# A change to a kernel

A Trainium2 kernel in raw Bass. Each change is traced through the code before it is run; then its result is given, and at the end why.

## The inputs

The reference program's inputs, by name, type and shape:

~~~text
x: float32 [32, 32, 512]
condB_thresholds: float32 [32]
condB_deltas: float32 [32]
condB_zeropoints: float32 [32]
itok_B_0_23: int32 [32]
L0_attn_in_proj_w: float32 [18560, 512]
L0_attn_conv_w: float32 [10240, 1, 4]
L0_attn_conv_b: float32 [10240]
L0_attn_dt_bias: float32 [128]
L0_attn_A_log: float32 [128]
L0_attn_D: float32 [128]
L0_attn_norm_w: float32 [8192]
L0_attn_out_w: float32 [512, 8192]
L0_cond2_W: float32 [512, 512]
L0_cond2_b: float32 [512]
L0_cond2_lora_As: float32 [32, 512, 16]
L0_cond2_lora_Bs: float32 [32, 16, 512]
L0_ffn_c1_w: float32 [16, 512]
L0_ffn_c2_w: float32 [1792, 16]
L0_ffn_w1: float32 [1792, 512]
L0_ffn_w2t: float32 [1792, 512]
~~~

## The kernel

This version passes the check below. Parts that the changes do not touch are left out, as marked.

~~~python
from contextlib import ExitStack
import concourse.bass as bass
from concourse import mybir
F32 = mybir.dt.float32
BF16 = mybir.dt.bfloat16
I32 = mybir.dt.int32
F32R = mybir.dt.float32r
ALU = mybir.AluOpType
ACT = mybir.ActivationFunctionType
AX = mybir.AxisListType
P = 128
B, L, HID = 32, 32, 512
TOK = B * L
TILES = TOK // P
HALF = TOK // 2
HT = TILES // 2
NB = P // L
K = HID // P
H, HP, NST, GROUPS, CK = 128, 64, 128, 8, 4
# ... lines 20 to 22 left out
SLOTS = CTILES // GROUPS
HEADS = 2
EPS = 1e-5
LEVELS = 32
NTH = 32
STEPS = NTH - 1
# ... lines 29 to 42 stand in the diff
BC_PAR = 2 * HID
WBC = 2 * HID + 2 * (CK + 1)
RING = 4
AHEAD = 2
PAIRS = SLOTS // 2
# ... lines 48 to 54 stand in the diff
        def sem(name):
            return ctx.enter_context(nc.semaphore(name))
        def wait(eng, s, value):
            if not isinstance(value, int) or value > 0:
                eng.wait_ge(s, value)
        ident = sb("ident", [P, P])
        neg_ident = sb("neg_ident", [P, P])
        ident16 = sb("ident16", [P, P], BF16)
        same_seq = sb("same_seq", [P, P])
        upto = sb("upto", [P, P])
        above = sb("above", [P, P])
        eye_pos = sb("eye_pos", [P, L])
        future = sb("future", [P, L])
# ... lines 68 to 74 stand in the diff
        xl = sb("xl", [P, K, TOK], F32R)
# ... lines 76 to 92 stand in the diff
        tmin = mx("tmin", [P, 1])
        twork = mx("twork", [P, 2, NTH])
        wdt = mx("wdt", [P, K * H])
        wdh, wdl = mx("wdh", [P, K * H], F32R), mx("wdl", [P, K * H], F32R)
        bias_dt = mx("bias_dt", [P, H])
        exp_a = mx("exp_a", [P, H])
# ... lines 99 to 130 left out
        w1h, w1l = sb("w1h", [P, K, FF], F32R), sb("w1l", [P, K, FF], F32R)
        eq = sb("eq", [P, NCH, FC // BLK, BLK], BF16)
        bmax, best = sb("bmax", [P, FC // BLK]), sb("best", [P, FC // BLK])
        c2s = sb("c2s", [RANK, FF])
# ... lines 135 to 150 stand in the diff
        pX, pG, pT, pY = ps["X"], ps["G"], ps["T"], ps["Y"]
        pO = [ps[f"O{j}"] for j in range(HT)]
        tab_in, x_in, x_again, acc_in, dt_in = sem("tab_in"), sem("x_in"), sem("x_again"), sem("acc_in"), sem("dt_in")
        const_ones, const_sel, const_done, const_dve = (
            sem("const_ones"), sem("const_sel"), sem("const_done"), sem("const_dve"))
        absx_done, sorted_done, mask_done, mask_free, mask_used, cell_done = (
            sem("absx_done"), sem("sorted_done"), sem("mask_done"), sem("mask_free"), sem("mask_used"), sem("cell_done"))
        dve_chain, act_chain = sem("dve_chain"), sem("act_chain")
        q_done, xh_done, xl_done = sem("q_done"), sem("xh_done"), sem("xl_done")
        dtp_done, dtz_done, act_dt, cum_mm, dts_done, cum_done = (
            sem("dtp_done"), sem("dtz_done"), sem("act_dt"), sem("cum_mm"), sem("dts_done"), sem("cum_done"))
        wdh_done, wdl_done = sem("wdh_done"), sem("wdl_done")
        raw_in = [sem(f"raw_in{i}") for i in range(2)]
        wo_in = [sem(f"wo_in{i}") for i in range(RING)]
        bd_in = sem("bd_in")
        wbc_in = sem("wbc_in")
        wh_done, wl_done, woh_done, wol_done, wbh_done, wbl_done = (
            sem("wh_done"), sem("wl_done"), sem("woh_done"), sem("wol_done"), sem("wbh_done"), sem("wbl_done"))
        bc_proj, x_proj, g_proj = sem("bc_proj"), sem("x_proj"), sem("g_proj")
        t_done, y_done, d_done, o_done = sem("t_done"), sem("y_done"), sem("d_done"), sem("o_done")
        cb_mm, v_done = sem("cb_mm"), sem("v_done")
        xt_done, xs_done, gate_done, gh_done = sem("xt_done"), sem("xs_done"), sem("gate_done"), sem("gh_done")
        gsq_done, exp_done, bc_act, tap_done = sem("gsq_done"), sem("exp_done"), sem("bc_act"), sem("tap_done")
        conv_step, conv_done = sem("conv_step"), sem("conv_done")
        bc_tap, bc_step, bc_conv = sem("bc_tap"), sem("bc_step"), sem("bc_conv")
        grp_done, m1_done, ddt_done, sco_done = sem("grp_done"), sem("m1_done"), sem("ddt_done"), sem("sco_done")
# ... lines 177 to 187 stand in the diff
            sem("f_hl"), sem("f_o"), sem("f_out"), sem("f_st"))
        block = ctx.enter_context(nc.Block())
        def run_groups(eng, body):
            body(0, 0)
            with eng.Fori(1, GROUPS - 1) as g:
# ... lines 193 to 198 left out
        def weights_at_rest(eng):
            for r in range(AHEAD):
                eng.wait_ge(raw_in[r], 16 * (2 * CTILES // 2 + 1))
                eng.wait_ge(wo_in[r], 16 * (2 * CTILES // RING + 1))
            eng.wait_ge(wbc_in, 16 * (2 * GROUPS + 1))
        def is_at(g, value):
            return isinstance(g, int) and g == value
        def seqs(ap):
            return ap.rearrange("p (b t) -> p b t", t=L)
# ... lines 208 to 213 left out
        def _(sp):
            for i, t in enumerate((th, deltas, zps)):
                sp.dma_start(tabs[:, i, 0:NTH], t.partition_broadcast(P)).then_inc(tab_in, 16)
            xi = masks[1].rearrange("p (k t) -> p k t", k=K)
            sp.dma_start(xi, x_cols[:, :, 0:HALF]).then_inc(x_in, 16)
            sp.dma_start(wdt[:, :], w_dt).then_inc(dt_in, 16)
            sp.dma_start(bias_dt[:, :], dt_bias.partition_broadcast(P)).then_inc(dt_in, 16)
            sp.dma_start(exp_a[:, :], a_log.partition_broadcast(P)).then_inc(dt_in, 16)
            sp.dma_start(wbc[:, :], w_bc[0]).then_inc(wbc_in, 16)
            for n in range(AHEAD):
# ... lines 224 to 231 stand in the diff
                if half == 2:
                    return
                d = g - half * GROUPS
                for s in range(SLOTS):
# ... lines 236 to 246 left out
                    if is_at(g, 0) and s == 2:
                        sp.wait_ge(xl_done, 1)
                        sp.dma_start(xi, x_cols[:, :, HALF:TOK]).then_inc(x_in, 16)
                    if finish and s == 0:
                        sp.wait_ge(mask_used, STEPS)
                        sp.dma_start(xi, x_cols[:, :, HALF:TOK]).then_inc(x_again, 16)
# ... lines 253 to 258 stand in the diff
                        for q in range(NB):
                            rows = slice(q * L, (q + 1) * L)
                            sp.dma_start(bd[rows, q, :], sco[rows, :]).then_inc(bd_in, 16)
            run_groups(sp, group)
# ... lines 263 to 270 stand in the diff
                if i >= 2:
                    sp.wait_ge(sl_done, i - 1)
                src = w1[:, i, :] if i < K else w2v[:, i - K, :]
                sp.dma_start(stage[:, i % 2, :], src).then_inc(stage_in[i % 2], 16)
            with sp.Fori(0, TILES) as t:
                sp.wait_ge(f_out, t + 1)
                sp.dma_start(out[t], acc[:, t, :]).then_inc(f_st, 16)
            sp.wait_ge(f_st, 16 * TILES)
        @block.gpsimd
# ... lines 280 to 288 stand in the diff
            def select(dst, src, op, fill, base, pattern, cm, step):
                if step:
                    pool.wait_ge(const_sel, step)
                nc.gpsimd.affine_select(out=dst, in_=src, compare_op=op, fill=fill, base=base,
                                        pattern=pattern, channel_multiplier=cm).then_inc(const_sel, 1)
            o_, s_, u_, a_, i_ = [t[:, :].rearrange("p (q i) -> p q i", q=NB)
                                  for t in (ones, same_seq, upto, above, ident)]
            select(s_, o_, ALU.is_ge, 0.0, 0, [[-L, NB], [0, L]], 1, 0)
            select(s_, s_, ALU.is_ge, 0.0, L - 1, [[L, NB], [0, L]], -1, 1)
# ... lines 298 to 303 stand in the diff
            nc.gpsimd.memset(bd[:, :, :], 0.0).then_inc(const_done, 1)
            def root(g):
                pool.wait_ge(var_read, g)
                nc.gpsimd.tensor_tensor(r4[:, :], v4[:, :], half_neg[:, :], ALU.pow).then_inc(r_done, 1)
            def group(g, half, quant=False, finish=False):
                for s in range(SLOTS if half < 2 else 1):
                    n = g * SLOTS + s
                    if s % 2 == 0 and half < 2:
# ... lines 312 to 315 left out
                        nc.gpsimd.tensor_tensor(
# ... lines 317 to 319 left out
                            ALU.mult).then_inc(m1_done, 1)
# ... lines 321 to 325 left out
                    src = gsq[:, :]
                    if s == 1:
                        wait(pool, v_done, g)
                        nc.gpsimd.tensor_tensor(gacc[:, :], src, ones[:, 0:1].broadcast_to([P, HALF]),
                                                ALU.mult).then_inc(gacc_done, 1)
                    else:
                        pool.wait_ge(gacc_done, n - 1)
# ... lines 333 to 338 stand in the diff
            def three(dst, terms, start=True, stop=True):
                for i, (sh, sl, mh, ml) in enumerate(terms):
                    pe.matmul(dst, sh, mh, start=(start and i == 0), stop=False)
                    pe.matmul(dst, sh, ml, start=False, stop=False)
                    mm = pe.matmul(dst, sl, mh, start=False, stop=(stop and i == len(terms) - 1))
                return mm
            def project(dst, hi, lo, half):
                tok = slice(half * HALF, (half + 1) * HALF)
                return three(dst[:, :], [(hi[:, k * P:(k + 1) * P], lo[:, k * P:(k + 1) * P],
                                          xh[:, k, tok], xl[:, k, tok]) for k in range(K)])
            def dt_projection(half):
                pe.wait_ge(wdl_done, 1)
                for j in range(HT):
                    at = (half * HT + j) * P
                    mm = three(pT[:, j * H:(j + 1) * H],
                               [(xh[:, k, at:at + P], xl[:, k, at:at + P], wdh[:, k * H:(k + 1) * H],
                                 wdl[:, k * H:(k + 1) * H]) for k in range(K)])
                mm.then_inc(dtp_done, 1)
            def running_sums(half):
                pe.wait_ge(dts_done, half + 1)
                pe.wait_ge(const_sel, 5)
                for j in range(HT):
                    mm = pe.matmul(pT[:, j * H:(j + 1) * H], upto[:, :], m1[:, :, :, :].rearrange(
                        "p j e i -> p (j e i)")[:, j * H:(j + 1) * H], start=True, stop=True)
                mm.then_inc(cum_mm, 1)
            def group(g, half, quant=False, finish=False):
                first = is_at(g, 0)
# ... lines 366 to 368 left out
                for s in range(SLOTS if half < 2 else 2):
# ... lines 370 to 396 left out
                    def turn_x():
                        pe.wait_ge(xs_done, n)
                        pe.wait_ge(exp_done, g * PAIRS + (s - 1) // 2 + 1 if s else g * PAIRS)
                        for j in range(HT):
                            mm = pe.transpose(pT[:, j * P:(j + 1) * P], xs[:, b1, j * P:(j + 1) * P], ident[:, :])
                        mm.then_inc(t_done, 1)
                    def y_products():
# ... lines 404 to 410 left out
                        for j in range(HT):
                            for e in range(HEADS):
                                at = (j * PH + e0 + e) * L
                                mm = pe.matmul(pY[e * HP:(e + 1) * HP, j * P:(j + 1) * P],
# ... lines 415 to 417 left out
                    def decay_sums():
# ... lines 419 to 421 left out
                        for j in range(HT):
                            dst = pT[:, j * PH * L:(j + 1) * PH * L]
# ... lines 424 to 428 left out
                            mm = pe.matmul(dst, ident16[:, :],
# ... lines 430 to 432 left out
                    def out_products():
# ... lines 434 to 438 left out
                        for j in range(HT):
                            at = slice(j * P, (j + 1) * P)
                            mm = three(pO[j][:, :], [(gh[:, b0, at], gl[:, b0, at], woh[:, b0, :], wol[:, b0, :])],
                                       start=(c == 0), stop=(c == SLOTS - 1))
                        mm.then_inc(o_done, 1)
                    def score_products():
                        pe.wait_ge(bc_act, 2 * (g + 1))
                        wait(pe, y2_done, SLOTS * g)
                        for j in range(HT):
                            mm = pe.matmul(pY[:, j * P:(j + 1) * P], bct[:, 0, j * P:(j + 1) * P],
                                           bct[:, 1, j * P:(j + 1) * P], start=True, stop=True)
                        mm.then_inc(cb_mm, 1)
                    def square_sums():
# ... lines 452 to 454 left out
                        for j in range(HT):
                            mm = pe.matmul(pG[:, j:j + 1], gacc[:, j * P:(j + 1) * P], ones[:, 0:1],
# ... lines 457 to 484 left out
                    else:
# ... lines 486 to 492 left out
                            out_products()
                        if own:
                            y_products()
                        if s == 1 and not first:
# ... lines 497 to 540 stand in the diff
                for i, bank in enumerate((pX, pG)):
                    at = slice(c * FC + i * FW, c * FC + (i + 1) * FW)
                    mm = pe.matmul(bank[:, 0:FW], vt[:, :], c2s[:, at], start=True, stop=True)
                mm.then_inc(f_i, 1)
            def neurons(n, c):
                wait(pe, f_sel, n)
                for i, bank in enumerate((pT, pY)):
                    at = slice(c * FC + i * FW, c * FC + (i + 1) * FW)
                    mm = three(bank[:, 0:FW], [(uh[:, k, :], ul[:, k, :], w1h[:, k, at], w1l[:, k, at])
                                               for k in range(K)])
                mm.then_inc(f_h, 1)
            def turn_h(n, c):
                pe.wait_ge(f_sel, n + 1)
                wait(pe, f_hl, n)
                for m in range(FT):
                    bank = (pO[1], pO[2])[m // 4]
                    mm = pe.transpose(bank[:, (m % 4) * P:(m % 4 + 1) * P], hsel[:, c, m * P:(m + 1) * P],
                                      ident[:, :])
                mm.then_inc(f_tr, 1)
            def ffn_out(n, c, t):
# ... lines 561 to 563 left out
                mm = three(pO[3][:, :], [(hth[:, m, :], htl[:, m, :], w2h[:, c * FT + m, :], w2l[:, c * FT + m, :])
# ... lines 565 to 594 left out
        def _(act):
            act.wait_ge(sorted_done, 1)
            act.wait_ge(x_in, 16)
            nc.scalar.activation(absx, masks[1], ACT.Abs).then_inc(absx_done, 1)
            act.wait_ge(absx_done, 1)
            def mask(step, b):
                act.wait_ge(mask_free, step + 1)
                nc.scalar.activation(masks[b], absx, ACT.Relu,
                                     bias=tneg[:, bass.ds(step + 1, 1)]).then_inc(mask_done, 1)
# ... lines 604 to 607 left out
            def high_part(dst, src):
                return nc.scalar.activation(dst, src, ACT.Copy)
            act.wait_ge(dt_in, 48)
            high_part(wdh[:, :], wdt[:, :]).then_inc(wdh_done, 1)
            act.wait_ge(wbc_in, 16)
            high_part(wbh[:, :], wbc[:, 0:2 * HID]).then_inc(wbh_done, 1)
# ... lines 614 to 619 stand in the diff
            def dt_functions(half):
                act.wait_ge(dtz_done, 2 * half + 1)
                nc.scalar.activation(ef, zf, ACT.Abs).then_inc(act_dt, 1)
                act.wait_ge(act_dt, 3 * half + 2)
# ... lines 624 to 626 left out
            def group(g, half, quant=False, finish=False):
                first = is_at(g, 0)
                for s in range(SLOTS if half < 2 else 1):
# ... lines 630 to 633 left out
                    def take_turned_x():
                        act.wait_ge(t_done, n)
                        nc.scalar.copy(xt[:, b1, :, :].rearrange("p j c -> p (j c)"), pT[:, :]).then_inc(xt_done, 1)
# ... lines 637 to 642 left out
                    if s == 0:
                        def bc_first_tap(i):
                            act.wait_ge(bc_proj, 2 * g + 1 + i)
                            wait(act, xs_done, SLOTS * g)
                            at = BC_PAR + i * (CK + 1) + CK - 1
# ... lines 648 to 653 left out
                        if own:
                            bc_first_tap(1)
                            for i in range(2):
                                act.wait_ge(bc_conv, 2 * g + 1 + i)
                                bias = wbc[:, BC_PAR + i * (CK + 1) + CK:BC_PAR + (i + 1) * (CK + 1)]
# ... lines 659 to 676 left out
                    if own and s == SLOTS - 1:
                        act.wait_ge(wbc_in, 16 * (g + 2))
                        high_part(wbh[:, :], wbc[:, 0:2 * HID]).then_inc(wbh_done, 1)
                    if own:
                        act.wait_ge(conv_done, n + 1)
                        nc.scalar.activation(xs[:, b0, :], xc[:, b0, :], ACT.Silu,
                                             bias=wo[:, s % RING, P_CB:P_CB + 1]).then_inc(xs_done, 1)
# ... lines 684 to 686 left out
                        nc.scalar.activation(gate[:, b0, :], pG[:, :], ACT.Silu).then_inc(gate_done, 1)
                    if own and s % 2 == 0:
                        act.wait_ge(d_done, g * PAIRS + s // 2 + 1)
                        nc.scalar.activation(dec[:, :, :, :].rearrange("p j e i -> p (j e i)"),
                                             pT[:, :], ACT.Exp).then_inc(exp_done, 1)
# ... lines 692 to 697 left out
                    if first and s == 4:
                        act.wait_ge(x_in, 32)
                        nc.scalar.activation(absx, masks[1], ACT.Abs).then_inc(absx_done, 1)
                    if lag1:
                        act.wait_ge(g_done, n)
                        nc.scalar.activation(gh[:, b1, :], gg[:, b1, :], ACT.Copy).then_inc(gh_done, 1)
# ... lines 704 to 739 stand in the diff
            def tile_input(t):
                wait(act, f_h, NCH * t)
                at = bass.ds(t * P, P)
                nc.scalar.activation(uh[:, :, :], xh[:, :, at].bitcast(F32), ACT.Copy)
                nc.scalar.activation(ul[:, :, :], xl[:, :, at].bitcast(F32), ACT.Copy).then_inc(f_ut, 1)
            def turned_high(count):
                act.wait_ge(f_tr, count)
                dst = hth[:, :, :].rearrange("p m c -> p (m c)")
                high_part(dst[:, 0:4 * P], pO[1][:, :])
                high_part(dst[:, 4 * P:FT * P], pO[2][:, 0:(FT - 4) * P]).then_inc(f_hh, 1)
# ... lines 750 to 755 stand in the diff
                router_input(t + 1)
                turned_high(NCH * t)
                turned_high(NCH * t + 1)
                tile_input(t + 1)
            for n in range(NCH * (TILES - 1), NCH * TILES + 1):
                turned_high(n)
        @block.vector
        def _(dve):
            chain = [0]
            def link(ins):
                chain[0] += 1
                ins.then_inc(dve_chain, 1)
                dve.wait_ge(dve_chain, chain[0])
            def low_part(dst, src, hi):
                return nc.vector.tensor_tensor(dst, src, hi.bitcast(F32), ALU.subtract)
# ... lines 771 to 787 left out
            def select(values, part, b, mask):
                return nc.vector.copy_predicated(values, mask.bitcast(I32), cell[:, b, part:part + 1].broadcast_to([P, QN]))
            start_selection()
            nc.vector.tensor_copy(cell[:, 0, :], tabs[:, 1:3, 1]).then_inc(mask_free, 2)
            def front_step(step, b):
# ... lines 793 to 798 left out
                select(zsel, 1, b, masks[b]).then_inc(mask_free, 1)
# ... lines 800 to 817 left out
            low_part(wdl[:, :], wdt[:, :], wdh[:, :]).then_inc(wdl_done, 1)
            dve.wait_ge(wbh_done, 1)
            low_part(wbl[:, :], wbc[:, 0:2 * HID], wbh[:, :]).then_inc(wbl_done, 1)
            dve.wait_ge(wh_done, 1)
            low_part(wl_[:, 0, :], wraw[:, 0, :], wh[:, 0, :]).then_inc(wl_done, 1)
            dve.wait_ge(x_again, 16)
            quantise(masks[0], masks[1], absx, dsel, zsel).then_inc(q_done, 8)
# ... lines 825 to 830 stand in the diff
            link(nc.vector.tensor_reduce(future[:, :], above[:, :].rearrange("p (q i) -> p i q", q=NB), AX.X, ALU.add))
            nc.vector.tensor_scalar(future16[:, :], future[:, :], MASKED, None, ALU.mult).then_inc(const_dve, 2)
            dve.wait_ge(const_dve, 3)
            dve.wait_ge(acc_in, 16)
            zf, ef, uf, lf, wf = dt_work()
            def dt_values(half):
# ... lines 837 to 839 left out
                nc.vector.tensor_tensor(th_(zf), th_(pT[:, :]), bias_dt[:, :].unsqueeze(1).broadcast_to([P, HT, H]),
                                        ALU.add).then_inc(dtz_done, 1)
                dve.wait_ge(act_dt, 3 * half + 3)
                nc.vector.tensor_scalar(uf, ef, 1.0, None, ALU.add).then_inc(dtz_done, 1)
# ... lines 844 to 860 left out
            def taps(src, dst, w, s_step, step, done):
                src, d = seqs(src), seqs(dst)
                for k in range(1, CK):
                    if k > 1:
                        dve.wait_ge(s_step, step + k - 1)
                    ins = nc.vector.scalar_tensor_tensor(out=d[:, :, k:], in0=src[:, :, :L - k],
# ... lines 867 to 871 left out
            def group(g, half, quant=False, finish=False):
                first = is_at(g, 0)
# ... lines 874 to 894 left out
                def scale_and_add():
# ... lines 896 to 899 left out
                    for j in range(HT):
                        a = acc[:, prev_half * HT + j, :]
                        ins = nc.vector.scalar_tensor_tensor(out=a, in0=pO[j][:, :], scalar=r4[:, j:j + 1], in1=a,
# ... lines 903 to 912 left out
                for s in range(SLOTS):
# ... lines 914 to 981 left out
                    if selecting:
                        select(zsel, 1, place, masks[place % 2]).then_inc(mask_used, 1)
                    if finish:
                        k, w = piece(s)
                        if s == 0:
                            dve.wait_ge(x_again, 32)
                            dve.wait_ge(mask_used, STEPS + 1)
                        p4 = [a.rearrange("p (k t) -> p k t", k=K)[:, k, w] for a in (masks[0], masks[1], absx, dsel, zsel)]
# ... lines 990 to 995 stand in the diff
                        ins = low_part(xl[:, k, at], p4[0], xh[:, k, at])
# ... lines 997 to 1038 stand in the diff
                iv = [b_[:, 0:FW].rearrange("p (n k) -> p n k", k=BLK) for b_ in (pX, pG)]
                e_ = eq[:, c, :, :]
                for i in range(2):
                    ins = nc.vector.tensor_reduce(bmax[:, i * HBK:(i + 1) * HBK], iv[i], AX.X, ALU.max)
                ins.then_inc(f_max, 1)
                dve.wait_ge(f_max, 2 * n + 1)
                for i in range(2):
                    ins = nc.vector.tensor_tensor(
# ... lines 1047 to 1050 left out
                nc.vector.tensor_tensor(e_, e_, rev[:, :, :], ALU.mult).then_inc(f_eq, 1)
# ... lines 1052 to 1056 left out
            def take_chosen(n, c):
# ... lines 1058 to 1060 left out
                for i in range(2):
                    ins = nc.vector.scalar_tensor_tensor(
# ... lines 1063 to 1065 left out
            def turned_low(count):
                dve.wait_ge(f_hh, count)
                dst, hi = (a[:, :, :].rearrange("p m c -> p (m c)") for a in (htl, hth))
                low_part(dst[:, 0:4 * P], pO[1][:, :], hi[:, 0:4 * P])
                low_part(dst[:, 4 * P:FT * P], pO[2][:, 0:(FT - 4) * P], hi[:, 4 * P:FT * P]).then_inc(f_hl, 1)
            def add_up(t, tile):
                dve.wait_ge(f_o, t)
                a = acc[:, tile, :].rearrange("p a n -> p (a n)")
                nc.vector.tensor_tensor(a, pO[3][:, :], a, ALU.add).then_inc(f_out, 1)
            def ffn_tile(t, first=False, last=False):
                n = NCH * t
                if first:
                    choose(0, 0)
                else:
# ... lines 1080 to 1085 stand in the diff
                if not last:
                    choose(n + 2, 0)
                take_chosen(n + 1, 1)
            ffn_tile(0, first=True)
            with dve.Fori(1, TILES - 1) as t:
                ffn_tile(t)
            ffn_tile(TILES - 1, last=True)
# ... lines 1093 to 1099 stand in the diff
    def tiles(w):
        m = w.shape[0] // P
        return w.reshape(m, P, K, P).transpose(0, 3, 2, 1).reshape(m, P, K * P)
    def again(a, n):
        return np.concatenate([a, a[:n]], axis=0)
    x = i["x"].reshape(TOK, HID)
# ... lines 1106 to 1114 left out
    return {
# ... lines 1116 to 1119 left out
        "zps": np.ascontiguousarray(i["condB_zeropoints"][::-1]),
        "itok": i["itok_B_0_23"],
        "w_raw": again(np.concatenate([tiles(x_), tiles(g_)], axis=2), AHEAD),
        "w_out": again(np.concatenate([ow, cwt[:CTILES], cbt[:CTILES], dd, nw], axis=2), AHEAD),
        "w_bc": again(np.concatenate([tiles(b_), tiles(c_), cwt[CTILES:nb], cbt[CTILES:nb], cwt[nb:], cbt[nb:]],
                                     axis=2), 1),
# ... lines 1126 to 1133 stand in the diff
        "c2": np.ascontiguousarray(i["L0_ffn_c2_w"].T),
        "w1": cols(i["L0_ffn_w1"]),
        "w2t": np.ascontiguousarray(i["L0_ffn_w2t"].reshape(NCH * FT, P, HID).transpose(1, 0, 2)).reshape(P, NCH * FT * HID),
    }
def kernel(**inputs):
    import numpy as np
# ... lines 1140 to 1152 left out
~~~

## The check

Each version is built for the chip and then run in the instruction-level simulator with its race detector on. The run must end, and the outputs must be finite and agree with the reference within bounds. A version can fail by a data race, a semaphore race, a deadlock, NaN or inf, wrong values, a read of memory that it has not written, or a refusal by the build. The simulator fills memory that was never written with NaN and refuses most reads of bytes that still belong to an earlier tile.

## Change 1, to the kernel above

~~~diff
--- before.py
+++ after.py
@@ -29,14 +29,16 @@
 TABLE = NTH + 1
 ROUND = 12582912.0
 MASKED = -1e30
-LORA = 32 * 16
+ADAPTERS = 32
 LORA_SCALE = 2.0
 FF, BLK, RANK = 1792, 32, 16
 NCH = 2
 FC = FF // NCH
 FT = FC // P
 FW = FC // 2
-SEQ_HALF = HALF // L
+SEQS = P // RANK
+LQ = B // SEQS
+LW = SEQS * L
 PAR = HID
 P_CW, P_CB, P_D, P_NW = PAR, PAR + CK, PAR + CK + 1, PAR + CK + 2
 WO = PAR + CK + 3
@@ -48,7 +50,7 @@
 PH = 2 * HEADS
 QSLOTS = (1, 3, 4, 5, 6)
 def build(nc, x_rows, x_cols, th, deltas, zps, itok, w_raw, w_out, w_bc, w_dt, dt_bias, a_log,
-          lora_a, lora_b, w2, b2, c1, c2, w1, w2t, out):
+          lora, lora_row, w2, b2, c1, c2, w1, w2t, out):
     with ExitStack() as ctx:
         def sb(name, shape, dt=F32):
             return ctx.enter_context(nc.sbuf_tensor(name, shape, dt))
@@ -68,7 +70,7 @@
         future16 = sb("future16", [P, L], BF16)
         ones = sb("ones", [P, P])
         half_neg = sb("half_neg", [P, HT])
-        slot_first = sb("slot_first", [P, K])
+        own_seq = sb("own_seq", [P, SEQS, L])
         rev = sb("rev", [P, FC // BLK, BLK], BF16)
         acc = sb("acc", [P, TILES, HID])
         xh = sb("xh", [P, K, TOK], F32R)
@@ -76,17 +78,29 @@
         c1s = sb("c1s", [P, K, RANK])
         c1h, c1l = sb("c1h", [P, K, RANK], F32R), sb("c1l", [P, K, RANK], F32R)
         bl = sb("bl", [P, K])
-        idx_i = sb("idx_i", [P, B], I32)
-        idx_f = sb("idx_f", [P, B])
-        pick = sb("pick", [P, K, B])
-        tmpb = sb("tmpb", [P, B])
+        idx_i = sb("idx_i", [P, LQ], I32)
+        idx_row = sb("idx_row", [P, 1], I32)
+        idx_f = sb("idx_f", [P, LQ])
+        idx_f32 = sb("idx_f32", [P, 1])
+        idx_at = sb("idx_at", [P, LQ], I32)
+        QN = K * HALF
+        selection = ExitStack()
+        absx, dsel, zsel, mask0 = (selection.enter_context(nc.sbuf_tensor(n, [P, QN], F32))[:, :]
+                                   for n in ("absx", "dsel", "zsel", "mask0"))
+        masks = [mask0, acc[:, HT:TILES, :].rearrange("p t n -> p (t n)")]
+        selection.close()
+        weights = ExitStack()
+        wlh, wll = (weights.enter_context(nc.sbuf_tensor(n, [P, K, HID], F32R)) for n in ("wlh", "wll"))
+        raw = ExitStack()
+        wl = raw.enter_context(nc.sbuf_tensor("wl", [P, K, HID], F32))
+        raw.close()
+        lg = weights.enter_context(nc.sbuf_tensor("lg", [P, LQ, 2 * HID], F32))
+        weights.close()
+        w2l = sb("w2l", [P, NCH * FT, HID], F32R)
+        uh, ul = sb("uh", [P, K, P], F32R), sb("ul", [P, K, P], F32R)
         mixer = ExitStack()
         def mx(name, shape, dt=F32):
             return mixer.enter_context(nc.sbuf_tensor(name, shape, dt))
-        QN = K * HALF
-        absx, dsel, zsel = mx("absx", [P, QN]), mx("dsel", [P, QN]), mx("zsel", [P, QN])
-        masks = [mx("mask0", [P, QN])[:, :], acc[:, HT:TILES, :].rearrange("p t n -> p (t n)")]
-        absx, dsel, zsel = absx[:, :], dsel[:, :], zsel[:, :]
         tabs = mx("tabs", [P, 3, TABLE])
         cell = mx("cell", [P, len(QSLOTS), 2])
         tneg = mx("tneg", [P, TABLE])
@@ -135,16 +149,14 @@
         vT = sb("vT", [RANK, TOK])
         vt = sb("vt", [RANK, P])
         linear = ExitStack()
-        x1T = linear.enter_context(nc.sbuf_tensor("x1T", [P, K, TOK], F32))
-        la, lb, wl = (linear.enter_context(nc.sbuf_tensor(n, [P, K, HID], F32)) for n in ("la", "lb", "wl"))
-        hm = linear.enter_context(nc.sbuf_tensor("hm", [P, K, HALF], F32))
+        lah, lal = (linear.enter_context(nc.sbuf_tensor(n, [P, LQ, K, P], F32R)) for n in ("lah", "lal"))
+        hm = linear.enter_context(nc.sbuf_tensor("hm", [P, LQ, LW], F32))
         linear.close()
-        w2h, w2l = sb("w2h", [P, NCH * FT, HID], F32R), sb("w2l", [P, NCH * FT, HID], F32R)
-        uh, ul = sb("uh", [P, K, P], F32R), sb("ul", [P, K, P], F32R)
+        w2h = sb("w2h", [P, NCH * FT, HID], F32R)
+        hsel = sb("hsel", [P, NCH, FC])
         staging = ExitStack()
         stage = staging.enter_context(nc.sbuf_tensor("stage", [P, 2, FF], F32))
         staging.close()
-        hsel = sb("hsel", [P, NCH, FC])
         hth, htl = sb("hth", [P, FT, P], F32R), sb("htl", [P, FT, P], F32R)
         ps = {n: ctx.enter_context(nc.psum_tensor("ps_" + n, [P, 512], F32))
               for n in ("X", "G", "T", "Y", "O0", "O1", "O2", "O3")}
@@ -177,11 +189,13 @@
         y2_done, g_done, gl_done, cb_done = sem("y2_done"), sem("g_done"), sem("gl_done"), sem("cb_done")
         var_read, evac_done = sem("var_read"), sem("evac_done")
         gacc_done, r_done = sem("gacc_done"), sem("r_done")
-        small_in, lin_in, c2_in = sem("small_in"), sem("lin_in"), sem("c2_in")
+        small_in, lin_in, lora_in, c2_in = sem("small_in"), sem("lin_in"), sem("lora_in"), sem("c2_in")
+        idx_done, wlh_done, wll_done = sem("idx_done"), sem("wlh_done"), sem("wll_done")
         stage_in = [sem(f"stage_in{i}") for i in range(2)]
         sh_done, sl_done = sem("sh_done"), sem("sl_done")
-        e_t, e_tc, e_h, e_hm, e_u, e_uh, e_ul, e_v, e_vc = (
-            sem("e_t"), sem("e_tc"), sem("e_h"), sem("e_hm"), sem("e_u"), sem("e_uh"), sem("e_ul"),
+        e_la, e_lah, e_lal = sem("e_la"), sem("e_lah"), sem("e_lal")
+        e_t, e_th, e_tl, e_h, e_hm, e_u, e_uh, e_ul, e_v, e_vc = (
+            sem("e_t"), sem("e_th"), sem("e_tl"), sem("e_h"), sem("e_hm"), sem("e_u"), sem("e_uh"), sem("e_ul"),
             sem("e_v"), sem("e_vc"))
         f_vt, f_ut, f_i, f_h, f_max, f_eq, f_sel, f_tr, f_hh, f_hl, f_o, f_out, f_st = (
             sem("f_vt"), sem("f_ut"), sem("f_i"), sem("f_h"), sem("f_max"), sem("f_eq"), sem("f_sel"), sem("f_tr"), sem("f_hh"),
@@ -224,8 +238,11 @@
                 sp.dma_start(wraw[:, n, :], w_raw[n]).then_inc(raw_in[n], 16)
                 sp.dma_start(wo[:, n, :], w_out[n]).then_inc(wo_in[n], 16)
             sp.dma_start(acc[:, 0:HT, :], x_rows[:, 0:HT, :]).then_inc(acc_in, 16)
-            for dst, src in ((c1s[:, :, :], c1), (bl[:, :], b2), (idx_i[:, :], itok.partition_broadcast(P))):
+            for dst, src in ((c1s[:, :, :], c1), (bl[:, :], b2), (idx_row[:, :], lora_row)):
                 sp.dma_start(dst, src).then_inc(small_in, 16)
+            for q in range(LQ):
+                sp.dma_start(idx_i[:, q:q + 1],
+                             itok[q * SEQS:(q + 1) * SEQS].unsqueeze(1).broadcast_to([SEQS, RANK])).then_inc(small_in, 16)
             sp.wait_ge(mask_used, 1)
             sp.dma_start(xi, x_cols[:, :, 0:HALF]).then_inc(x_again, 16)
             def group(g, half, quant=False, finish=False):
@@ -253,6 +270,8 @@
                     if is_at(g, GROUPS) and s == 0:
                         sp.wait_ge(q_done, 16)
                         sp.dma_start(acc[:, HT:TILES, :], x_rows[:, HT:TILES, :]).then_inc(acc_in, 16)
+                        sp.wait_ge(xl_done, 2)
+                        sp.dma_start(wl[:, :, :], w2).then_inc(lin_in, 16)
                     if s % 2 == 0:
                         sp.wait_ge(sco_done, g * PAIRS + s // 2 + 1)
                         wait(sp, y_done, n)
@@ -263,8 +282,6 @@
             sp.wait_ge(evac_done, 2 * GROUPS)
             sp.wait_ge(gsq_done, 2 * CTILES)
             weights_at_rest(sp)
-            for dst, src in ((la, lora_a), (wl, w2), (lb, lora_b)):
-                sp.dma_start(dst[:, :, :], src).then_inc(lin_in, 16)
             sp.dma_start(c2s[:, :], c2).then_inc(c2_in, 16)
             w2v = w2t.rearrange("p (c n) -> p c n", n=FF)
             for i in range(2 * K):
@@ -280,9 +297,6 @@
         def _(pool):
             nc.gpsimd.memset(ones[:, :], 1.0).then_inc(const_ones, 1)
             nc.gpsimd.memset(half_neg[:, :], -0.5).then_inc(const_ones, 1)
-            for k in range(K):
-                nc.gpsimd.iota(slot_first[:, k:k + 1], pattern=[[0, 1]], base=P * k, channel_multiplier=1,
-                               allow_small_or_imprecise_dtypes=True).then_inc(const_ones, 1)
             nc.gpsimd.iota(rev[:, :, :], pattern=[[0, FC // BLK], [-1, BLK]], base=BLK, channel_multiplier=0,
                            allow_small_or_imprecise_dtypes=True).then_inc(const_ones, 1)
             pool.wait_ge(const_ones, 1)
@@ -298,6 +312,10 @@
             select(u_, s_, ALU.is_ge, 0.0, 0, [[L, NB], [1, L]], -1, 2)
             select(i_, o_, ALU.is_equal, 0.0, 0, [[L, NB], [1, L]], -1, 3)
             select(a_, s_, ALU.is_gt, 0.0, 0, [[-L, NB], [-1, L]], 1, 4)
+            select(own_seq[:, :, :], ones[:, 0:1].unsqueeze(2).broadcast_to([P, SEQS, L]), ALU.is_ge, 0.0, 0,
+                   [[-RANK, SEQS], [0, L]], 1, 5)
+            select(own_seq[:, :, :], own_seq[:, :, :], ALU.is_ge, 0.0, RANK - 1,
+                   [[RANK, SEQS], [0, L]], -1, 6)
             pool.wait_ge(const_sel, 5)
             nc.gpsimd.tensor_scalar(neg_ident[:, :], ident[:, :], -1.0, None, ALU.mult).then_inc(const_done, 1)
             nc.gpsimd.tensor_copy(ident16[:, :], ident[:, :]).then_inc(const_done, 1)
@@ -333,6 +351,13 @@
                         nc.gpsimd.tensor_tensor(gacc[:, :], gacc[:, :], src, ALU.add).then_inc(gacc_done, 1)
                 if half == 2:
                     root(g)
+                if is_at(g, GROUPS):
+                    pool.wait_ge(idx_done, 2)
+                    pool.wait_ge(wll_done, 1)
+                    for q in range(LQ):
+                        nc.gpsimd.indirect_dma_start(
+                            out=lg[:, q, :], out_offset=None, in_=lora,
+                            in_offset=bass.IndirectOffsetOnAxis(ap=idx_at[:, q:q + 1], axis=0)).then_inc(lora_in, 16)
             run_groups(pool, group)
         @block.tensor
         def _(pe):
@@ -497,44 +522,61 @@
                             square_sums()
             run_groups(pe, group)
             pe.wait_ge(evac_done, 2 * GROUPS)
+            base = [pO, [pX, pG, pT, pY]]
+            pe.wait_ge(lora_in, 16 * LQ)
+            pe.wait_ge(wll_done, 1)
             for t in range(TILES):
                 bank = (pX, pG)[t % 2]
                 if t >= 2:
-                    pe.wait_ge(e_tc, t - 1)
+                    pe.wait_ge(e_tl, t - 1)
                 for k in range(K):
                     mm = pe.transpose(bank[:, k * P:(k + 1) * P], acc[:, t, k * P:(k + 1) * P], ident[:, :])
                 mm.then_inc(e_t, 1)
-            pe.wait_ge(e_tc, TILES)
-            pe.wait_ge(lin_in, 16 * 3)
+                if t % 2:
+                    q, bank = t // 2, (pT, pY)[(t // 2) % 2]
+                    if q >= 2:
+                        pe.wait_ge(e_lal, q - 1)
+                    for k in range(K):
+                        mm = pe.transpose(bank[:, k * P:(k + 1) * P], lg[:, q, k * P:(k + 1) * P], ident[:, :])
+                    mm.then_inc(e_la, 1)
+            def linear(h, o):
+                tok = slice(h * HALF, (h + 1) * HALF)
+                three(base[h][o][:, :], [(wlh[:, k, o * P:(o + 1) * P], wll[:, k, o * P:(o + 1) * P],
+                                          xh[:, k, tok], xl[:, k, tok]) for k in range(K)], stop=False)
+            def adapters_first(h):
+                for q in range(2 * h, 2 * h + 2):
+                    tok = slice(q * LW, (q + 1) * LW)
+                    mm = three((pX, pG)[h][:, (q % 2) * LW:(q % 2 + 1) * LW],
+                               [(lah[:, q, k, :], lal[:, q, k, :], xh[:, k, tok], xl[:, k, tok]) for k in range(K)])
+                mm.then_inc(e_h, 1)
+            def adapters_second(h):
+                pe.wait_ge(e_hm, h + 1)
+                for o in range(K):
+                    for q in range(2 * h, 2 * h + 2):
+                        mm = pe.matmul(base[h][o][:, (q % 2) * LW:(q % 2 + 1) * LW],
+                                       lg[:, q, HID + o * P:HID + (o + 1) * P], hm[:, q, :], start=False, stop=(q % 2 == 1))
+                    mm.then_inc(e_u, 1)
+            pe.wait_ge(e_tl, HT)
+            for o in range(K):
+                linear(0, o)
+            pe.wait_ge(e_lal, LQ)
+            pe.wait_ge(e_tl, TILES)
+            for h in range(2):
+                adapters_first(h)
+            for o in (2, 3):
+                linear(1, o)
+            adapters_second(0)
+            pe.wait_ge(e_hm, 2)
+            for o in (0, 1):
+                linear(1, o)
+            adapters_second(1)
             for h in range(2):
                 tok = slice(h * HALF, (h + 1) * HALF)
-                for m in range(K):
-                    if h:
-                        pe.wait_ge(e_hm, m + 1)
-                    for k in range(K):
-                        mm = pe.matmul((pX, pG, pT, pY)[m][:, :], la[:, k, m * P:(m + 1) * P], x1T[:, k, tok],
-                                       start=(k == 0), stop=(k == K - 1))
-                    mm.then_inc(e_h, 1)
-                for o in range(K):
-                    if h:
-                        pe.wait_ge(e_ul, o + 1)
-                        if o == 0:
-                            pe.wait_ge(e_vc, 1)
-                    for k in range(K):
-                        pe.matmul(pO[o][:, :], wl[:, k, o * P:(o + 1) * P], x1T[:, k, tok],
-                                  start=(k == 0), stop=False)
-                    if o == 0:
-                        pe.wait_ge(e_hm, K * (h + 1))
-                    for m in range(K):
-                        mm = pe.matmul(pO[o][:, :], lb[:, m, o * P:(o + 1) * P], hm[:, m, :],
-                                       start=False, stop=(m == K - 1))
-                    mm.then_inc(e_u, 1)
                 pe.wait_ge(e_ul, K * (h + 1))
-                three(pO[0][0:RANK, :], [(c1h[:, k, :], c1l[:, k, :], xh[:, k, tok], xl[:, k, tok])
+                three(pO[h][0:RANK, :], [(c1h[:, k, :], c1l[:, k, :], xh[:, k, tok], xl[:, k, tok])
                                          for k in range(K)]).then_inc(e_v, 1)
             pe.wait_ge(c2_in, 16)
             pe.wait_ge(e_vc, 2)
-            pe.wait_ge(e_hm, 2 * K)
             pe.wait_ge(sl_done, K)
             def router(n, c):
                 wait(pe, f_eq, 3 * (n - 1) + 1)
@@ -614,6 +656,8 @@
             act.wait_ge(raw_in[0], 16)
             high_part(wh[:, 0, :], wraw[:, 0, :]).then_inc(wh_done, 1)
             nc.scalar.activation(exp_a[:, :], exp_a[:, :], ACT.Exp).then_inc(act_dt, 1)
+            act.wait_ge(small_in, 16 * (3 + LQ))
+            high_part(c1h[:, :, :], c1s[:, :, :]).then_inc(act_chain, 1)
             act.wait_ge(q_done, 8)
             high_part(xh[:, :, 0:HALF], masks[0].rearrange("p (k t) -> p k t", k=K)).then_inc(xh_done, 8)
             zf, ef, uf, lf, wf = dt_work()
@@ -704,36 +748,44 @@
                         if not (first and s < 2):
                             act.wait_ge(gacc_done, n - 1)
                         nc.scalar.activation(gsq[:, :], gg[:, b1, :], ACT.Square).then_inc(gsq_done, 1)
+                    if is_at(g, GROUPS) and s == 4:
+                        act.wait_ge(lin_in, 16)
+                        high_part(wlh[:, :, :], wl[:, :, :]).then_inc(wlh_done, 1)
                     if finish:
                         k, w = piece(s)
                         act.wait_ge(q_done, 8 + s + 1)
                         high_part(xh[:, k, HALF + w.start:HALF + w.stop],
                                   masks[0].rearrange("p (k t) -> p k t", k=K)[:, k, w]).then_inc(xh_done, 1)
             run_groups(act, group)
-            act.wait_ge(small_in, 48)
-            high_part(c1h[:, :, :], c1s[:, :, :]).then_inc(act_chain, 1)
             weights_at_rest(act)
-            for t in range(TILES):
-                act.wait_ge(e_t, t + 1)
-                nc.scalar.copy(x1T[:, :, t * P:(t + 1) * P],
-                               (pX, pG)[t % 2][:, :].rearrange("p (k c) -> p k c", k=K)).then_inc(e_tc, 1)
             def split_high(i):
                 act.wait_ge(stage_in[i % 2], 16 * (i // 2 + 1))
                 dst = w1h[:, i, :] if i < K else w2h[:, :, :].rearrange("p m n -> p (m n)")[:, (i - K) * FF:(i - K + 1) * FF]
                 high_part(dst, stage[:, i % 2, :]).then_inc(sh_done, 1)
+            for t in range(TILES):
+                act.wait_ge(e_t, t + 1)
+                high_part(xh[:, :, t * P:(t + 1) * P],
+                          (pX, pG)[t % 2][:, :].rearrange("p (k c) -> p k c", k=K)).then_inc(e_th, 1)
+                if t % 2:
+                    q = t // 2
+                    act.wait_ge(e_la, q + 1)
+                    high_part(lah[:, q, :, :].rearrange("p k c -> p (k c)"), (pT, pY)[q % 2][:, :]).then_inc(e_lah, 1)
+            split_high(0)
+            split_high(1)
             for h in range(2):
                 tok = slice(h * HALF, (h + 1) * HALF)
-                split_high(2 * h)
+                act.wait_ge(e_u, K * (h + 1))
                 for o in range(K):
-                    act.wait_ge(e_u, K * h + o + 1)
-                    nc.scalar.activation(xh[:, o, tok], pO[o][:, :], ACT.Identity, bias=bl[:, o:o + 1]).then_inc(e_uh, 1)
-                split_high(2 * h + 1)
+                    bank = (pO, (pX, pG, pT, pY))[h][o]
+                    nc.scalar.activation(xh[:, o, tok], bank[:, :], ACT.Identity, bias=bl[:, o:o + 1]).then_inc(e_uh, 1)
+                if h == 0:
+                    split_high(2)
+                    split_high(3)
+            for h in range(2):
                 act.wait_ge(e_v, h + 1)
-                nc.scalar.copy(vT[:, tok], pO[0][0:RANK, :]).then_inc(e_vc, 1)
+                nc.scalar.copy(vT[:, h * HALF:(h + 1) * HALF], pO[h][0:RANK, :]).then_inc(e_vc, 1)
             act.wait_ge(e_ul, 2 * K)
             act.wait_ge(e_vc, 2)
-            for i in range(K, 2 * K):
-                split_high(i)
             def router_input(t):
                 wait(act, f_i, NCH * t)
                 nc.scalar.copy(vt[:, :], vT[:, bass.ds(t * P, P)]).then_inc(f_vt, 1)
@@ -750,6 +802,9 @@
             router_input(0)
             tile_input(0)
             router_input(1)
+            for i in range(K, 2 * K):
+                split_high(i)
+            act.wait_ge(sl_done, 2 * K)
             turned_high(1)
             tile_input(1)
             with act.Fori(1, TILES - 1) as t:
@@ -825,6 +880,14 @@
             dve.wait_ge(q_done, 8)
             dve.wait_ge(xh_done, 8)
             low_part(xl[:, :, 0:HALF], masks[0].rearrange("p (k t) -> p k t", k=K), xh[:, :, 0:HALF]).then_inc(xl_done, 1)
+            dve.wait_ge(small_in, 16 * (3 + LQ))
+            link(nc.vector.tensor_scalar(idx_f[:, :], idx_i[:, :], float(ADAPTERS - 1), 0.0, ALU.min, ALU.max))
+            nc.vector.tensor_copy(idx_f32[:, :], idx_row[:, :]).then_inc(idx_done, 1)
+            dve.wait_ge(idx_done, 1)
+            nc.vector.tensor_scalar(idx_at[:, :], idx_f[:, :], float(RANK), idx_f32[:, :], ALU.mult, ALU.add
+                                    ).then_inc(idx_done, 1)
+            dve.wait_ge(act_chain, 1)
+            link(low_part(c1l[:, :, :], c1s[:, :, :], c1h[:, :, :]))
             dve.wait_ge(const_sel, 5)
             nc.vector.tensor_reduce(eye_pos[:, :], ident[:, :].rearrange("p (q i) -> p i q", q=NB), AX.X,
                                     ALU.add).then_inc(const_dve, 1)
@@ -990,6 +1053,9 @@
                         quantise(*p4).then_inc(q_done, 1)
                     if not (first and s < 1):
                         g_low(s, n)
+                    if is_at(g, GROUPS) and s == 4:
+                        dve.wait_ge(wlh_done, 1)
+                        low_part(wll[:, :, :], wl[:, :, :], wlh[:, :, :]).then_inc(wll_done, 1)
                     if finish:
                         dve.wait_ge(xh_done, 8 + s + 1)
                         at = slice(HALF + w.start, HALF + w.stop)
@@ -997,42 +1063,42 @@
                         if s == SLOTS - 1:
                             ins.then_inc(xl_done, 1)
             run_groups(dve, group)
-            dve.wait_ge(small_in, 48)
-            dve.wait_ge(const_ones, 7)
-            dve.wait_ge(act_chain, 1)
-            link(low_part(c1l[:, :, :], c1s[:, :, :], c1h[:, :, :]))
-            link(nc.vector.tensor_copy(idx_f[:, :], idx_i[:, :]))
-            for k in range(K):
-                link(nc.vector.tensor_scalar(pick[:, k, :], idx_f[:, :], -float(RANK), slot_first[:, k:k + 1],
-                                             ALU.mult, ALU.add))
-                link(nc.vector.tensor_scalar(tmpb[:, :], pick[:, k, :], 0.0, LORA_SCALE, ALU.is_ge, ALU.mult))
-                link(nc.vector.scalar_tensor_tensor(out=pick[:, k, :], in0=pick[:, k, :], scalar=RANK - 0.5,
-                                                    in1=tmpb[:, :], op0=ALU.is_lt, op1=ALU.mult))
+            weights_at_rest(dve)
             def split_low(i):
                 dve.wait_ge(sh_done, i + 1)
                 flat = w2l[:, :, :].rearrange("p m n -> p (m n)"), w2h[:, :, :].rearrange("p m n -> p (m n)")
                 at = slice((i - K) * FF, (i - K + 1) * FF)
                 dst, hi = (w1l[:, i, :], w1h[:, i, :]) if i < K else (flat[0][:, at], flat[1][:, at])
                 low_part(dst, stage[:, i % 2, :], hi).then_inc(sl_done, 1)
+            for t in range(TILES):
+                dve.wait_ge(e_th, t + 1)
+                at = slice(t * P, (t + 1) * P)
+                low_part(xl[:, :, at], (pX, pG)[t % 2][:, :].rearrange("p (k c) -> p k c", k=K),
+                         xh[:, :, at]).then_inc(e_tl, 1)
+                if t % 2:
+                    q = t // 2
+                    dve.wait_ge(e_lah, q + 1)
+                    low_part(lal[:, q, :, :].rearrange("p k c -> p (k c)"), (pT, pY)[q % 2][:, :],
+                             lah[:, q, :, :].rearrange("p k c -> p (k c)")).then_inc(e_lal, 1)
+            for h in range(2):
+                dve.wait_ge(e_h, h + 1)
+                nc.vector.scalar_tensor_tensor(
+                    out=hm[:, 2 * h:2 * h + 2, :], in0=(pX, pG)[h][:, :].rearrange("p (q t) -> p q t", q=2),
+                    scalar=LORA_SCALE, in1=own_seq[:, :, :].rearrange("p b t -> p (b t)").unsqueeze(1)
+                    .broadcast_to([P, 2, LW]), op0=ALU.mult, op1=ALU.mult).then_inc(e_hm, 1)
+            split_low(0)
+            split_low(1)
             for h in range(2):
                 tok = slice(h * HALF, (h + 1) * HALF)
-                if h:
-                    dve.wait_ge(e_u, K)
-                for m in range(K):
-                    dve.wait_ge(e_h, K * h + m + 1)
-                    nc.vector.tensor_tensor(
-                        seqs(hm[:, m, :]), seqs((pX, pG, pT, pY)[m][:, :]),
-                        pick[:, m, h * SEQ_HALF:(h + 1) * SEQ_HALF].unsqueeze(2).broadcast_to([P, SEQ_HALF, L]),
-                        ALU.mult).then_inc(e_hm, 1)
-                split_low(2 * h)
                 for o in range(K):
+                    bank = (pO, (pX, pG, pT, pY))[h][o]
                     dve.wait_ge(e_uh, K * h + o + 1)
-                    nc.vector.scalar_tensor_tensor(out=xl[:, o, tok], in0=pO[o][:, :], scalar=bl[:, o:o + 1],
+                    nc.vector.scalar_tensor_tensor(out=xl[:, o, tok], in0=bank[:, :], scalar=bl[:, o:o + 1],
                                                    in1=xh[:, o, tok].bitcast(F32), op0=ALU.add,
                                                    op1=ALU.subtract).then_inc(e_ul, 1)
-                split_low(2 * h + 1)
-            for i in range(K, 2 * K):
-                split_low(i)
+                if h == 0:
+                    split_low(2)
+                    split_low(3)
             NBK, HBK = FC // BLK, FW // BLK
             def choose(n, c):
                 dve.wait_ge(f_i, n + 1)
@@ -1080,6 +1146,9 @@
                     turned_low(n)
                 choose(n + 1, 1)
                 take_chosen(n, 0)
+                if first:
+                    for i in range(K, 2 * K):
+                        split_low(i)
                 if not first:
                     add_up(t, bass.ds(t - 1, 1))
                 turned_low(n + 1)
@@ -1093,7 +1162,7 @@
             turned_low(NCH * TILES)
             add_up(TILES, slice(TILES - 1, TILES))
 _ORDER = ["x_rows", "x_cols", "th", "deltas", "zps", "itok", "w_raw", "w_out", "w_bc", "w_dt", "dt_bias", "a_log",
-          "lora_a", "lora_b", "w2", "b2", "c1", "c2", "w1", "w2t"]
+          "lora", "lora_row", "w2", "b2", "c1", "c2", "w1", "w2t"]
 def _layout(np, i):
     def cols(w):
         return np.ascontiguousarray(w.T.reshape(K, P, w.shape[0]).transpose(1, 0, 2))
@@ -1126,8 +1195,9 @@
         "w_dt": cols(d_).reshape(P, K * H),
         "dt_bias": i["L0_attn_dt_bias"],
         "a_log": i["L0_attn_A_log"],
-        "lora_a": np.ascontiguousarray(i["L0_cond2_lora_As"].transpose(1, 0, 2).reshape(K, P, LORA).transpose(1, 0, 2)),
-        "lora_b": np.ascontiguousarray(i["L0_cond2_lora_Bs"].reshape(K, P, HID).transpose(1, 0, 2)),
+        "lora": np.concatenate([i["L0_cond2_lora_As"].transpose(0, 2, 1), i["L0_cond2_lora_Bs"]],
+                               axis=2).reshape(ADAPTERS * RANK, 2 * HID),
+        "lora_row": (np.arange(P, dtype=np.int32) % RANK).reshape(P, 1),
         "w2": cols(i["L0_cond2_W"]),
         "b2": np.ascontiguousarray(i["L0_cond2_b"].reshape(K, P).T),
         "c1": cols(i["L0_ffn_c1_w"]),
~~~

### Trace

1. Hunks in order.
 - Constants: `SEQS`=8, `LQ`=4, `LW`=256.
 - Inputs: `lora`, `lora_row` replace `lora_a`, `lora_b`.
 - SBUF: `own_seq`, index tiles, stacked regions `selection`, `weights`, `raw`; `w2l`, `uh`, `ul` move; `linear` now holds `lah`, `lal`, `hm`; `hsel` leaves the staging overlay.
 - Semaphores: `lora_in`, `idx_done`, `wlh_done`, `wll_done`, `e_la*`, `e_th`, `e_tl`.
 - SP: seven `small_in` loads; `wl` load moves to group 8.
 - Pool: four iotas go, two selects come, four indirect gathers.
 - PE: transposes, linear and adapter products on all eight banks.
 - ACT and DVE: matching evacuations; w2 splits move into the first FFN tile.
 - Host: layout of `lora`.

2. Space. Bases in bytes: six 512-byte constants, `ident16` 256, `eye_pos`/`future`/`future16`/`half_neg` 336, `own_seq` 1024, `rev` 1792, `acc`+`xh`+`xl` 49152, c1 tiles 768, small index tiles and `bl` 72: about 56.5 thousand. The selection region is 4·8192 = 32768, and `w2l` 28672 + `uh`,`ul` 4096 is also 32768. Late region: w1 57344, `eq` 3584, `bmax`+`best` 224, `c2s` 7168, `vT` 4096, `vt` 512, `w2h` 28672, `hsel` 7168, `stage` 14336 = 123104. The total is about 212350, against about 208 KiB usable by the Trainium skill's SBUF page. Rounding small tiles to 32 bytes adds under 200, so it fits narrowly. The mixer's own size is left out; the base grows by only about 170 bytes there, since 32 KiB moved out of it.

3. Overlay at the selection region: `wlh` on `absx`, `wll` on `dsel`, `wl` on `zsel`, `lg` (16 KiB) on `zsel` and `mask0`. Could `wl` land while selection data is live? SP first has `sp.wait_ge(xl_done, 2)`, incremented by the last `low_part(xl..., p4[0], ...)`, after every `quantise`. ACT's `wlh` write waits `lin_in` 16, behind that. DVE's `wll` waits `wlh_done`. Pool's gather waits `wll_done` 1, so both readers of `wl` are finished. The body of `dt_work` is left out, so whether it touches these bytes cannot be shown.

4. Indices. `small_in` gets 3+4 = 7 DMAs, and both consumers wait 16·7 = 112, the full total. Each gather column has partition p = 16·s + r, sequence 8q+s; source `[SEQS, RANK]` with step 0 inside gives 128 elements for `[P,1]`. The count agrees; the shapes differ, and nothing printed shows a refusal. `idx_at` = adapter·16 + p%16, at most 511 of 512 rows. The same-engine chain has `link` after `idx_f` and `idx_done` 1 after `idx_f32`; Pool waits 2.

5. Layout: `As.transpose(0,2,1)` is [32,16,512], joined to Bs [32,16,512], so each gathered row is 1024 wide. `lg[:, q, :]` is 1024 wide. Column block q covers tokens 256q to 256q+255, sequences 8q to 8q+7. `own_seq` keeps 0 ≤ p−16b ≤ 15. Values agree.

6. Removed wait `const_ones, 7`: does anything still order `rev` and the new `own_seq` for DVE? DVE prints only `const_sel, 5`, while `own_seq` takes increments 6 and 7. Pool issues the iota and selects ahead of all its group work, including `r_done` for the `r4` that DVE uses in `scale_and_add`. The Trainium skill's TensorE page gives Pool per-Q7 strict FIFO and its GPSIMD page completes an instruction only when all cores are done, so a later Pool completion covers them. The line waiting on `r_done` is left out, but `scale_and_add` cannot read `r4` without it. In-place select 7 waits 6. Closed.

7. PE transposes. t=0,1 use pX, pG; t=2 waits `e_tl` 1; t=7 waits 6. ACT reads after `e_t`, DVE after `e_th`, so the bank is not shared. At t=1,3 q=0,1 use pT, pY; t=5 waits `e_lal` 1, t=7 waits 2. Prior group readers of these banks precede `evac_done` 16.

8. Products. `linear(0,o)` fills pO0..3 after `e_tl` 4. `adapters_first` uses pX, pG only after `e_tl` 8. Its second `start=True` clears bits of finished columns, not data. `linear(1,2..3)` uses pT, pY after `e_lal` 4. `linear(1,0..1)` reuses pX, pG after `e_hm` 2, when DVE has read both. `adapters_second` adds with `start=False` onto set bits, halves 0:256 and 256:512, so the sums are complete.

9. Does ACT overwrite `xh` under PE? It waits `e_u` 4 for half 0 and 8 for half 1; all products of that half precede the count in PE order. DVE's `xl` write follows `e_uh`. pO0 and pO1 for `e_v` wait `e_ul` 4 and 8. pO1 is next written by `turn_h`, behind `e_vc` 2.

10. Late overlays. `w2h` covers `lah`, `lal`, `hm`; `w2l` covers `wlh`, `wll` and part of `lg`; `uh`,`ul` cover the rest of `lg`. All PE readers end by `e_u` 8, which ACT waits and DVE inherits through `e_uh` 8. `hth`+`htl` = 7168 bytes cover exactly `stage[:,0]`. ACT has `act.wait_ge(sl_done, 2 * K)` before `turned_high(1)`; DVE has done its own splits by then. `hsel` no longer shares `stage`, so `take_chosen(0,0)` before the splits is safe. The last `wraw` and `wbc` DMAs, and the last into `wo` slots 0 and 1, are closed for DVE by `weights_at_rest(dve)`.

11. Could the moved splits deadlock? `router_input(1)` needs `f_i` 2; PE's second router needs `f_eq` 1 from `choose(0,0)`. DVE's `choose(1,1)` and `take_chosen(0,0)` need `f_i` 2 and `f_h` 1, with w1 ready at `sl_done` 4. Then ACT splits 4,5; SP issues 6 at `sl_done` 5, which DVE supplies; 7 likewise. `turned_low(1)` comes afterwards. No cycle. PE's reading of w2 needs `f_hl`-ordered `htl`, which follows `split_low(7)` on DVE.

12. No fault is found. The riskiest access is the gather into `lg` over `wl` and `mask0`, closed by `pool.wait_ge(wll_done, 1)` and SP's `xl_done` 2. Residual doubt lies in the tight space, the reshaping index DMA and the hidden `dt_work`. The forecast is a pass.

Verdict before the run: it passes the check (chance of passing: 75 in 100).

### Result

The version passed the check.

## Why change 1 passed

A near version failed with a data race:

~~~text
RaceCondition: Single-core race (core 0)
WRITE(hsel) without proper synchronization with prior op READ(stage) which is Activation instruction #1284, but this WRITE is only synchronized with Activation instructions through #1282.
Prior Instruction I-5876 : ACT Activation wait:S[stage_in0]>=48 out=[dt.float32r@w2h_set:[[7168, 128], [1, 1792]]] in=[dt.float32@stage_set:[[3584, 128], [1, 1792]], 0, 1, 0] func=ActivationFunctionType.Copy  update:S[sh_done]++1
[cut]
~~~

From that version to this one:

~~~diff
--- before.py
+++ after.py
@@ -154,8 +154,8 @@
         linear.close()
         w2h = sb("w2h", [P, NCH * FT, HID], F32R)
+        hsel = sb("hsel", [P, NCH, FC])
         staging = ExitStack()
         stage = staging.enter_context(nc.sbuf_tensor("stage", [P, 2, FF], F32))
         staging.close()
-        hsel = sb("hsel", [P, NCH, FC])
         hth, htl = sb("hth", [P, FT, P], F32R), sb("htl", [P, FT, P], F32R)
         ps = {n: ctx.enter_context(nc.psum_tensor("ps_" + n, [P, 512], F32))
@@ -805,4 +805,5 @@
             for i in range(K, 2 * K):
                 split_high(i)
+            act.wait_ge(sl_done, 2 * K)
             turned_high(1)
             tile_input(1)
~~~

The easiest break was the overlay of late buffers on `stage`. The change moves the w2 splits behind the first tile's choosing: in `ffn_tile(0, first=True)`, `take_chosen(n, 0)` runs before `split_low(i)` for i = 4 to 7. In the near version `hsel` was allocated after `staging.close()`, so its 7168 bytes were `stage[:, 0]`.

The message names `WRITE(hsel)` against `READ(stage)`. The reader waits `stage_in0` for 48 and writes `w2h_set` from its first element, which is `split_high(4)`, since 16·(4//2+1) = 48. The writer is likely `take_chosen(0, 0)`, as DVE's wait for `sh_done` 5 comes later.

Here `hsel = sb("hsel", [P, NCH, FC])` stands before `staging`, so no byte is shared. `hth` and `htl`, 3584 bytes each, now fall on `stage[:, 0]`. ACT writes `hth` only after `act.wait_ge(sl_done, 2 * K)`, when DVE has finished every `split_low`. DVE writes `htl` after its own splits and `f_hh`. The second line guards a neighbouring hazard that the message does not name; without it alone, not run.

The rule comes from the message: a write over shared bytes must be ordered after the other engine's read.

The trace in hindsight. The forecast was right. Step 10 decided it: it found `hsel` off `stage`, recounted `hth`+`htl` as 7168 bytes on `stage[:,0]`, and named the `sl_done` wait. Step 11 showed that this wait makes no cycle, with SP issuing load 6 at `sl_done` 5. Step 2's sum recounts to 212344 bytes before rounding, about 500 under the usable space of about 212,800. Steps 3 and 6 rested partly on left-out lines, the body of `dt_work` and the wait on `r_done`; step 7 took the earlier bank readers as behind `evac_done`. The result settles for the checker the space, the index DMA with unequal shapes, and those overlaps. It settles nothing about the chip.

To carry over. When a change moves staged splits later than the first use of buffers that overlay the staging area, recompute which bytes each buffer shares and find, for every writer, the wait that covers the last split's readers on both engines.
